# A change to a kernel

A Trainium2 kernel in raw Bass. Each change is traced through the code before it is run; then its result is given, and at the end why.

## The inputs

From the reference program:

~~~python
kernel_name = 'mk_metaformer_d1_conv_nchw768_r4_6ead0f'
~~~

The reference program's inputs, by name, type and shape:

~~~text
x: float32 [8, 192, 16, 16]
L0_conv_Wq: float32 [192, 192]
L0_conv_Wk: float32 [192, 192]
L0_conv_Wv: float32 [192, 192]
L0_conv_Wo_w: float32 [192, 192]
L0_conv_Wo_b: float32 [192]
L0_conv_rel_pos_bias: float32 [12, 225]
L0_conv_rel_coords: int32 [64, 64]
L0_ffn_Ws: float32 [192, 9]
L0_ffn_bs: float32 [9]
L0_ffn_W1: float32 [9, 192, 768]
L0_ffn_b1: float32 [9, 768]
L0_ffn_W2: float32 [9, 768, 192]
L0_ffn_b2: float32 [9, 192]
~~~

## The kernel

This version passes the check below. Parts that the changes do not touch are left out, as marked.

~~~python
from contextlib import ExitStack
import concourse.bass as bass
from concourse import mybir
F32 = mybir.dt.float32
F16 = mybir.dt.float16
I32 = mybir.dt.int32
U32 = mybir.dt.uint32
ALU = mybir.AluOpType
ACT = mybir.ActivationFunctionType
AX = mybir.AxisListType.X
B, C, IMG = 8, 192, 16
WS, NH = 8, 12
HD = C // NH
L = WS * WS
T = 128
NT = B * IMG * IMG // T
TPI = IMG * IMG // T
CH = 96
NE, FF = 9, 768
NF = FF // 128
NR = (NT * T + (NE - 1) * (T - 1)) // T
TBL = (2 * WS - 1) ** 2
TH = (TBL + 1) // 2
# ... lines 24 to 29 left out
VW = HD + 1
PASSES = ((0, 0), (0, 1), (1, 0))
SF = 64.0
S_SCALE = 1.0 / float(HD) ** 0.5
LC = C - 128
TAIL = 128 - LC
HW = C + LC
XW = HW + C + TAIL
# ... lines 38 to 43 stand in the diff
HI, MIX, BIAS, LO = range(4)
X_HI, X_MIX, X_LO, X_BIAS = range(4)
PACKED = ((HI, X_HI, 128), (LO, X_HI, 128), (HI, X_LO, 128), (MIX, X_MIX, 128), (BIAS, X_BIAS, KB))
def packed_transposes(pe, bank, rows, ident16):
    for block in range(4):
        mm = pe.transpose(bank[:, block, :], rows[:, block * 128:(block + 1) * 128], ident16[:, :])
    return mm
def to_windows(ap):
    return ap.rearrange("p (w i j) -> p i w j", w=2, j=WS)
# ... lines 53 to 60 stand in the diff
        def sbw(name, shape, dt):
            return whole.enter_context(nc.sbuf_tensor(name, shape, dt))
        def sem(name):
            return whole.enter_context(nc.semaphore(name))
        ident = sbw("ident", [128, 128], F32)
        ident16 = sbw("ident16", [128, 128], F16)
        ones16 = sbw("ones16", [128, 128], F16)
        w1s = sbw("w1s", [128, NE, 4, FF], F16)
        w1stage = sbw("w1stage", [128, 2, FF], F32)
        w2stage = sbw("w2stage", [128, NF, C], F32)
        b2s = sbw("b2s", [128, C], F16)
        pid = sbw("pid", [128, 1], F32)
        ohc = sbw("ohc", [128, T], F16)
        w2s = sbw("w2s", [128, NE, 2, NF, C], F16)
        x2 = sbw("x2", [128, NT, C], F32)
        xhl = sbw("xhl", [128, NT, XW], F16)
        xhT = sbw("xhT", [128, NT, 4, T], F16)
        lg = sbw("lg", [128, NT, NE], F32)
        tri = sbw("tri", [128, 128], F16)
        ltm = sbw("ltm", [128, NE, NE], F32)
        eio = sbw("eio", [128, NE], F32)
        kio = sbw("kio", [128, NT], F32)
        jio = sbw("jio", [128, NR], F32)
        pmax = sbw("pmax", [128, NT], F32)
        omp = sbw("omp", [128, NT], F32)
# ... lines 86 to 91 stand in the diff
def fused(nc, stage_1, stage_2, whole):
# ... lines 93 to 114 left out
    def _(pe):
        tile = stage_2["tensor"](pe)
        stage_1["tensor"](pe, tile)
        for n in range(DRAIN, LAST_TILE_STEP):
            tile(n)
def attention(nc, g):
# ... lines 121 to 127 stand in the diff
    mats = [g["Wq"], g["Wk"], g["Wv"], g["Wo_w"]]
# ... lines 129 to 133 left out
    HP = 32
    LG = L // 4
    with ExitStack() as ctx:
        def sb(name, shape, dt):
            return ctx.enter_context(nc.sbuf_tensor(name, shape, dt))
        def pb(name, cols, dt=F32):
            return g["whole"].enter_context(nc.psum_tensor(name, [128, cols], dt))
        def sem(name):
            return g["whole"].enter_context(nc.semaphore(name))
# ... lines 143 to 151 left out
        on = sb("on", [128, C], F32)
# ... lines 153 to 168 left out
        zeros = xhT[:, NT - 2:, :, :].rearrange("p t b n -> p (t b n)")[:, 0:FF]
# ... lines 170 to 189 left out
        p_x = pb("p_x", 512)
# ... lines 191 to 199 left out
        small_loaded = sem("small_loaded")
# ... lines 201 to 207 stand in the diff
        tails_ready = sem("tails_ready")
# ... lines 209 to 211 left out
        small_lo = sem("small_lo")
# ... lines 213 to 222 left out
        w1_hi = sem("w1_hi")
# ... lines 224 to 227 left out
        w1_lo = sem("w1_lo")
        w2_hi = sem("w2_hi")
        w2_lo = sem("w2_lo")
# ... lines 231 to 264 left out
        xh_lo = sem("xh_lo")
        xhT_mm = sem("xhT_mm")
# ... lines 267 to 287 stand in the diff
        def values(h):
            return p_v[h * L:(h + 1) * L, 0:C].rearrange("p (w n d) -> p w n d", w=2, n=NP)
        def score_cols(place):
            return slice(place * GW, (place + 1) * GW)
        def stages(step, program, functions, split):
            by_name = {f.__name__: f for f in functions}
            quarter = 2 * (step - FIRST_SPLIT)
            for name, lag in program:
                if name == "split":
# ... lines 297 to 302 stand in the diff
            names = [name for name, _ in PE_PROGRAM]
            lags = dict(PE_PROGRAM)
            n = t + lags[stage] - lags[other] + (names.index(other) < names.index(stage))
            return max(0, min(n, NT))
        def sync_part(sp):
            def packed(stage, weights, loaded):
                sp.dma_start(stage[:, HI, :], weights[0:128]).then_inc(loaded, 16)
# ... lines 310 to 346 left out
            for e in range(NE):
# ... lines 348 to 359 left out
                if e == 0:
                    sp.wait_ge(small_lo, 6)
                    sp.wait_ge(w1_zeroed, 16)
                    sp.dma_start(b1_rows.rearrange("a e f -> e a f"), b1hl).then_inc(b1_parked, 16)
                    sp.wait_ge(b1_parked, 16)
# ... lines 365 to 371 stand in the diff
        def gpsimd_part(pool):
            pool.memset(ident[:, :], 0.0).then_inc(consts0, 1)
            pool.memset(ident16[:, :], 0.0).then_inc(consts0, 1)
            pool.memset(tri[:, :], 1.0).then_inc(consts0, 1)
            pool.memset(mask8[:, :], 1.0).then_inc(consts0, 1)
            pool.memset(ltm[:, :, :], 1.0).then_inc(consts0, 1)
            pool.memset(zeros, 0.0).then_inc(consts0, 1)
# ... lines 379 to 400 left out
            pool.iota(jio[:, :], [[1, NR]], base=0, channel_multiplier=0,
                      allow_small_or_imprecise_dtypes=True).then_inc(consts0, 1)
            pool.iota(pid[:, :], [[0, 1]], base=0, channel_multiplier=1,
                      allow_small_or_imprecise_dtypes=True).then_inc(consts0, 1)
# ... lines 405 to 410 stand in the diff
                pool.tensor_tensor(s, s, mx[:, t % 2, :].unsqueeze(2).to_broadcast([128, NH, L]),
                                   ALU.subtract).then_inc(s_sub, 1)
            def inverse_deviation(t, ln, eps, ready, shifted, done):
                r = rstd[:, ln, t % 2:t % 2 + 1]
                pool.wait_ge(ready, t + 1)
                pool.tensor_scalar(r, mv[:, ln, t % 2, 1:2], eps, None, ALU.add).then_inc(shifted, 1)
# ... lines 417 to 426 left out
            def xh_low(t):
                pool.wait_ge(xh_hi, t + 1)
                pool.tensor_tensor(xhl[:, t, HW:HW + C], xhf[:, :], xhl[:, t, 0:C], ALU.subtract
                                   ).then_inc(xh_lo, 1)
            def split_low(e, k):
                if k < 2:
                    pool.wait_ge(w1_hi, 2 * e + k + 1)
                    c = slice(k * FF // 2, (k + 1) * FF // 2)
# ... lines 435 to 440 stand in the diff
                else:
                    r = slice((k - 2) * NF // 2, (k - 1) * NF // 2)
# ... lines 443 to 453 stand in the diff
                              .to_broadcast([128, HL * L])).then_inc(idx_loaded[i], 16)
            def keep_weights():
                for m, bank in enumerate((p_qk, p_v, p_t[0], p_t[1])):
                    act.wait_ge(wt_mm, m + 1)
                    by_half = bank[0:CH, 0:2 * C].rearrange("p (k o) -> p k o", k=2)
                    if m == 1:
                        act.activation(wT[:, :, C:C + RG], by_half[:, :, 128:C], ACT.Copy)
                        act.activation(wT[:, :, C + RG:2 * C], by_half[:, :, 0:128], ACT.Copy).then_inc(wt_kept, 1)
# ... lines 462 to 517 left out
            def keep_attendedT(t):
# ... lines 519 to 521 left out
                act.activation(oT[0:CH, :, :], p_n[0:CH, 0:2 * T].rearrange("p (k n) -> p k n", k=2),
                               ACT.Copy).then_inc(oT_ready, 1)
            def xh_high(t):
                act.wait_ge(xh_ready, t + 1)
                act.activation(xhl[:, t, C:HW], xhf[:, 128:C], ACT.Copy)
                act.activation(xhl[:, t, 0:C], xhf[:, :], ACT.Copy).then_inc(xh_hi, 1)
            def keep_xhT(t):
                act.wait_ge(xhT_mm, t + 1)
# ... lines 530 to 536 stand in the diff
            def split_high(e, k):
                if k < 2:
                    if k == 0:
                        act.wait_ge(w1_loaded, 16 * 3 * (e + 1))
                    c = slice(k * FF // 2, (k + 1) * FF // 2)
                    act.activation(w1stage[:, :, c], w1stage[:, :, c], ACT.Copy, scale=SF).then_inc(w1_scaled, 1)
# ... lines 543 to 566 left out
        def vector_part(dve, tile):
# ... lines 568 to 588 left out
            def small_weights():
                dve.wait_ge(small_hi, 4)
                dve.wait_ge(consts, 1)
                for lo, src, hi in (
                        (ws16[:, LO, :], wsr[:, HI, :], ws16[:, HI, :]),
                        (ws16[LC:128, MIX, :], wsr[LC:128, MIX, :], ws16[LC:128, MIX, :]),
                        (ws16[LC:LC + 1, BIAS, :], wsr[LC:LC + 1, BIAS, :], ws16[LC:LC + 1, BIAS, :]),
                        (b2s[ER:2 * ER, :], b2stage[ER:2 * ER, :], b2s[ER:2 * ER, :]),
                        (b1hl[:, 1, :], b1stage, b1hl[:, 0, :])):
                    dve.scalar_tensor_tensor(out=lo, in0=src, scalar=SF, in1=hi, op0=ALU.mult,
# ... lines 599 to 604 stand in the diff
            def one_hots():
                for i in range(2):
                    dve.wait_ge(away_ready, i + 1)
                    for k in range(2):
                        dve.tensor_scalar(hot[:, k, i * HL:(i + 1) * HL, :].rearrange("p l m -> p (l m)"),
                                          away[0:TH, i, :], float(k * TH), None, ALU.is_equal).then_inc(hot_ready, 1)
# ... lines 611 to 682 left out
            def xh(t):
                dve.wait_ge(rstd2, t + 1)
                if t >= 1:
                    dve.wait_ge(xh_hi, t)
                    dve.wait_ge(xh_lo, t)
                dve.scalar_tensor_tensor(out=xhf[:, :], in0=x2[:, t, :], scalar=mv[:, 1, t % 2, 0:1],
                                         in1=rstd[:, 1, t % 2:t % 2 + 1].to_broadcast([128, C]),
                                         op0=ALU.subtract, op1=ALU.mult).then_inc(xh_ready, 1)
# ... lines 691 to 696 stand in the diff
                    table_low()
                    more_constants()
                    tails()
# ... lines 700 to 706 stand in the diff
            pe.wait_ge(consts, 1)
            def transpose_weights():
                pe.wait_ge(watt_loaded, 16 * 4)
                for m, bank in enumerate((p_qk, p_v, p_t[0], p_t[1])):
                    for k in range(2):
                        for r in range(2):
                            mm = pe.transpose(bank[0:CH, k * C + r * CH:k * C + (r + 1) * CH],
# ... lines 714 to 733 left out
            def bank_read(stage, t, readers):
                for other, read, per_tile in readers:
                    n = ahead(stage, t, other)
                    if n >= 1:
                        pe.wait_ge(read, per_tile * n)
# ... lines 739 to 831 left out
            def output_projection(t):
                pe.wait_ge(oT_ready, t + 1)
                bank_read("output_projection", t, P_X_READ)
                for k in range(2):
                    mm = pe.matmul(p_x[:, 0:C], oT[0:CH + 1 - k, k, :], woT[0:CH + 1 - k, k, :],
                                   start=(k == 0), stop=(k == 1))
                mm.then_inc(wo_mm, 1)
            def xh_to_channels(t):
                pe.wait_ge(xh_lo, t + 1)
                bank_read("xh_to_channels", t, P_N_READ)
                if t == 0:
# ... lines 843 to 848 stand in the diff
                if t == 0:
                    pe.wait_ge(small_lo, 6)
                for n, (w, b, rows) in enumerate(PACKED):
                    mm = pe.matmul(p_x[:, 0:NE], xhT[0:rows, t, b, :], ws16[0:rows, w, :], start=(n == 0),
                                   stop=(n == len(PACKED) - 1))
                mm.then_inc(lg_mm, 1)
            P_X_READ = (("x_to_tokens", x_kept, 1), ("output_projection", x2_ready, 1), ("logits", lg_kept, 1))
            P_N_READ = (("normed_to_channels", xnT_ready, 1), ("attended_to_channels", oT_ready, 1),
                        ("xh_to_channels", xhT_ready, 1))
            P_V_READ = (("project_values", v_kept[0], 1), ("project_values", v_kept[1], 1), ("attend", o_norm, 1))
            for step in range(STEPS):
                if step == 1:
# ... lines 861 to 884 stand in the diff
    MIX_STEP = FIRST + NR + 3
    def common_at(t):
        return t if t < FIRST else t + NR
# ... lines 888 to 892 left out
        first = 3 * (step - MIX_STEP)
# ... lines 894 to 896 left out
    with ExitStack() as ctx:
        def sb(name, shape, dt):
            return ctx.enter_context(nc.sbuf_tensor(name, shape, dt))
        def sem(name):
            return g["whole"].enter_context(nc.semaphore(name))
        hf = sb("hf", [128, 2, 2, HF * T], F32)
# ... lines 903 to 914 stand in the diff
        tokT = sb("tokT", [128, YB, 4, T], F16)
        yo = sb("yo", [128, YB, C], F32)
        sel = w1stage[:, :, :].rearrange("p b f -> p (b f)")[:, 0:GB * C].rearrange("p (g c) -> p g c", g=GB)
# ... lines 918 to 920 left out
        p_y = [front["p_qk"], front["p_v"]]
        p_k = front["p_n"]
        p_f = [front["p_x"], p_k]
# ... lines 924 to 939 stand in the diff
        h_mm = [sem("h_mm0"), sem("h_mm1")]
# ... lines 941 to 945 left out
        y_stored = [sem(f"y_stored{i}") for i in range(YB)]
        gathered = [sem(f"gathered{i}") for i in range(GB)]
        mixed = sem("mixed")
        fin_mm = sem("fin_mm")
# ... lines 950 to 977 stand in the diff
            for t in range(NT):
                if t >= GB:
                    pool.wait_ge(mixed, t - GB + 1)
                pool.indirect_dma_start(out=sel[:, t % GB, :], out_offset=None, in_=ys,
                                        in_offset=bass.IndirectOffsetOnAxis(ap=row[:, t:t + 1], axis=0)
                                        ).then_inc(gathered[t % GB], 16)
        def sync_part(sp):
# ... lines 985 to 1000 stand in the diff
                             ).then_inc(out_stored[b % 2], 16)
            for i in range(2):
                sp.wait_ge(out_stored[i], 16 * B // 2)
        def scalar_part(act):
            def hidden(n):
                for h in range(2):
# ... lines 1007 to 1010 left out
                    act.activation(hp[:, n % 2, 0, HF * h:HF * h + HF, :],
                                   p_h[n % 2][h][:, 0:HF * T].rearrange("p (f t) -> p f t", f=HF), ACT.Gelu,
                                   scale=1.0 / SF).then_inc(h_hi[h], 1)
                    act.activation(hf[:, n % 2, h, :], p_h[n % 2][h][:, 0:HF * T], ACT.Gelu, scale=1.0 / SF
                                   ).then_inc(h_act[h], 1)
            def keep_result(t):
# ... lines 1017 to 1019 left out
                    act.wait_ge(out_stored[b % 2], 16 * (b // 2))
# ... lines 1021 to 1050 stand in the diff
        def vector_part(dve):
            links = [0]
            def link(ins):
                links[0] += 1
                ins.then_inc(chain, 1)
                dve.wait_ge(chain, links[0])
            def by_expert(column):
# ... lines 1058 to 1085 stand in the diff
                link(dve.tensor_reduce(tiles, above, AX, ALU.add))
                before = big[:, 0:NE * NE].rearrange("p (e k) -> p e k", e=NE)
# ... lines 1088 to 1101 stand in the diff
                link(dve.tensor_tensor(passed, end[:, 1:NE].unsqueeze(1).to_broadcast(chosen),
# ... lines 1103 to 1120 stand in the diff
                return e
            def weights_2(j, e):
                if j >= 2:
                    dve.wait_ge(y_mm, routed_at(j - 2) + 1)
                dve.tensor_copy(w2d[:, j % 2, :, :, :], w2s[:, e, :, :, :]).then_inc(w2_copied, 1)
# ... lines 1126 to 1151 left out
            def mix(t):
# ... lines 1153 to 1157 left out
                    dve.wait_ge(fin_mm, t - FB + 1)
# ... lines 1159 to 1180 stand in the diff
                    weights_2(j, e)
                for t in mixes(n):
                    mix(t)
            return tile
        def tensor_part(pe):
            def hidden(n):
                kind, i = TILES[n]
# ... lines 1188 to 1201 left out
                else:
                    pe.wait_ge(w1_copied, i + 1)
                    pe.wait_ge(tok_loaded[i % YB], 16 * (i // YB + 1))
                    w, xT = w1d[:, i % 2, :, :], tokT[:, i % YB, :, :]
                for f in range(NF):
                    for m, (a, b, rows) in enumerate(PACKED):
                        mm = pe.matmul(p_h[n % 2][f // HF][:, (f % HF) * T:(f % HF + 1) * T],
                                       w[0:rows, a, f * 128:(f + 1) * 128], xT[0:rows, b, :],
# ... lines 1210 to 1217 stand in the diff
                    pe.wait_ge(y_kept, n - 1)
                elif n == 1:
                    pe.wait_ge(front["o_norm"], NT)
                else:
                    pe.wait_ge(front["q_kept"], NT)
                    pe.wait_ge(front["kbd_ready"], NT)
                    pe.wait_ge(front["ohc_ready"], 1)
                if kind == "common":
                    w, chosen = w2s[:, 0, :, :, :], ohc[:, :]
                else:
# ... lines 1228 to 1230 left out
                    w, chosen = w2d[:, i % 2, :, :, :], ohe[:, i:i + 1].to_broadcast([128, T])
                y = p_y[n % 2][:, 0:C]
                pe.matmul(y, chosen, b2s[:, :], start=True, stop=False)
                for f in range(NF):
                    if f % HF == 0:
                        pe.wait_ge(h_lo[f // HF], n + 1)
                    for m, (a, b) in enumerate(PASSES):
# ... lines 1238 to 1253 stand in the diff
                    pe.wait_ge(fin_kept, t - 1)
                for k in range(2):
                    mm = pe.transpose(p_f[t % 2][0:CH, k * T:(k + 1) * T], fin[:, t % FB, k * CH:(k + 1) * CH],
# ... lines 1257 to 1262 stand in the diff
                if n < N:
# ... lines 1264 to 1275 left out
def kernel(**inputs):
# ... lines 1277 to 1282 left out
    for name in _INS:
        a = _np.ascontiguousarray(inputs[name])
        arrays[f"in_{name}_dram"] = a
        args.append(nc.dram_tensor(f"in_{name}_dram", a.shape, _mybir.dt.from_np(a.dtype), kind="ExternalInput").ap())
    for i, (shape, dtype) in enumerate(_OUTS):
        dt = _mybir.dt.from_np(_np.dtype(dtype))
        args.append(nc.dram_tensor(f"out_{i}_dram", shape, dt, kind="ExternalOutput").ap())
# ... lines 1290 to 1293 left out
~~~

## The check

Each version is built for the chip and then run in the instruction-level simulator with its race detector on. The run must end, and the outputs must be finite and agree with the reference within bounds. A version can fail by a data race, a semaphore race, a deadlock, NaN or inf, wrong values, a read of memory that it has not written, or a refusal by the build. The simulator fills memory that was never written with NaN and refuses most reads of bytes that still belong to an earlier tile.

## Change 1, to the kernel above

~~~diff
--- before.py
+++ after.py
@@ -38,6 +38,10 @@
 ONE = HW + C
 KB = LC + 2
 DRAIN = 5
+GROUP = 4
+ROUTE_STEP = 2 * GROUP + 3
+REG = (NT + 2) * T
+RANK = 2 * T
 DRAIN_STEP = NT + 2
 LAST_TILE_STEP = NT + NR + 2
 ER = 32
@@ -53,8 +57,8 @@
 def to_raster(ap):
     return ap.rearrange("p (i w j) -> p w i j", w=2, j=WS)
 def build(nc, x, Wq, Wk, Wv, Wo_w, Wo_b, rpb, rel, Ws, bs, W1, b1, W2, b2, out):
-    xs = nc.dram_tensor("sorted_tokens", ((NR + NT) * T, XW), F16, kind="Internal").ap()
-    ys = nc.dram_tensor("sorted_outputs", (NR * T, C), F32, kind="Internal").ap()
+    xs = nc.dram_tensor("sorted_tokens", (NE * REG, XW), F16, kind="Internal").ap()
+    ys = nc.dram_tensor("sorted_outputs", (NE * REG, C), F32, kind="Internal").ap()
     b1_rows = nc.dram_tensor("b1_rows", (2, NE, FF), F16, kind="Internal").ap()
     bias_by_head = nc.dram_tensor("bias_by_head", (NH, L, L), F32, kind="Internal").ap()
     with ExitStack() as whole:
@@ -86,6 +90,14 @@
         slot = sbw("slot", [128, NT], U32)
         row = sbw("row", [128, NT], U32)
         etile = sbw("etile", [1, NR], I32)
+        rtile = sbw("rtile", [1, NR], I32)
+        rpad = sbw("rpad", [1, NE], I32)
+        void = sbw("void", [128, XW], F16)
+        oh = sbw("oh", [128, NT, NE], F16)
+        cand = sbw("cand", [128, NT, NE], F32)
+        r16 = sbw("r16", [128, 4, NT], F32)
+        eio9 = sbw("eio9", [128, NE], F32)
+        base16 = sbw("base16", [128, NE], F16)
         stage_1 = attention(nc, locals())
         stage_2 = experts(nc, locals(), stage_1)
         fused(nc, stage_1, stage_2, whole)
@@ -121,7 +133,8 @@
     (ident, ident16, ones16, w1s, w2s,  x2, xhl, xhT, lg, tri, ltm, eio, kio, jio, xs) = (
         g[n] for n in ("ident", "ident16", "ones16", "w1s", "w2s", "x2", "xhl", "xhT",
                        "lg", "tri", "ltm", "eio", "kio", "jio", "xs"))
-    ohc = g["ohc"]
+    ohc, oh, cand, r16, eio9, base16, slot, void, ys = (
+        g[n] for n in ("ohc", "oh", "cand", "r16", "eio9", "base16", "slot", "void", "ys"))
     b2s, pid, w1stage, w2stage = (g[n] for n in ("b2s", "pid", "w1stage", "w2stage"))
     x, Wo_b, rpb, rel, Ws, bs, W1, b1, W2, b2 = (
         g[n] for n in ("x", "Wo_b", "rpb", "rel", "Ws", "bs", "W1", "b1", "W2", "b2"))
@@ -201,7 +214,7 @@
         tab_loaded = sem("tab_loaded")
         w1_loaded = sem("w1_loaded")
         w2_loaded = sem("w2_loaded")
-        xs_zeroed = sem("xs_zeroed")
+        y_zeroed = sem("y_zeroed")
         consts0 = sem("consts0")
         consts = sem("consts")
         dve_consts = sem("dve_consts")
@@ -267,21 +280,28 @@
         xhT_ready = sem("xhT_ready")
         lg_mm = sem("lg_mm")
         lg_kept = sem("lg_kept")
+        route_consts = sem("route_consts")
+        route_link = sem("route_link")
+        oh_ready = sem("oh_ready")
+        rank_mm = sem("rank_mm")
+        slots_ready = sem("slots_ready")
+        scattered = sem("scattered")
         PE_PROGRAM = (("x_to_tokens", 0), ("project_values", 1), ("weights_to_keys_1", 4),
                       ("output_projection", 5), ("xh_to_channels", 7), ("project", 1), ("scores", 2),
-                      ("attend", 4), ("logits", 7), ("normed_to_channels", 0),
+                      ("attend", 4), ("ranks", 0), ("logits", 7), ("normed_to_channels", 0),
                       ("weights_to_keys_0", 3), ("keep_busy", 1), ("attended_to_channels", 4))
+        ROUTING = ("choose", "ranks", "slots")
         ACT_PROGRAM = (("keep_x", 0), ("keep_attendedT", 5), ("keep_values_0", 1), ("split", 0),
                        ("keep_queries", 1), ("keep_xhT", 7), ("exponentials", 3), ("xh_high", 6), ("split", 0),
                        ("keep_normedT", 0), ("weightsT_0", 3))
-        DVE_PROGRAM = (("statistics_1", 0), ("keep_values_1", 1), ("weightsT_1", 4),
+        DVE_PROGRAM = (("statistics_1", 0), ("choose", 0), ("keep_values_1", 1), ("weightsT_1", 4),
                        ("residual", 5), ("xh", 6), ("normed", 0), ("head_blocks", 1), ("add_bias", 2),
-                       ("normalise", 4), ("keep_logits", 7), ("row_max", 2))
+                       ("normalise", 4), ("slots", 0), ("keep_logits", 7), ("row_max", 2))
         POOL_PROGRAM = (("rstd_1", 0), ("softmax_shift", 3), ("split", 0), ("rstd_2", 5), ("xh_low", 6),
-                        ("split", 0))
-        STEPS = NT + 1 + max(lag for program in (PE_PROGRAM, ACT_PROGRAM, DVE_PROGRAM, POOL_PROGRAM)
+                        ("split", 0), ("scatter", 3 * GROUP))
+        STEPS = NT + 1 + max(lag for program in (PE_PROGRAM, ACT_PROGRAM, DVE_PROGRAM)
                              for _, lag in program)
-        QUARTERS = 4 * (NE - 1)
+        QUARTERS = 4 * NE
         FIRST_SPLIT = 2
         STEPS = max(STEPS, FIRST_SPLIT + QUARTERS // 2)
         BIAS_BANKS = (p_s[:, 0:512], p_s[:, 512:1024])
@@ -297,6 +317,10 @@
                     if 0 <= quarter < QUARTERS:
                         split(quarter // 4, (0, 2, 1, 3)[quarter % 4])
                         quarter += 1
+                elif name in ROUTING:
+                    group, rest = divmod(step - ROUTE_STEP, GROUP)
+                    if rest == 0 and 0 <= group < NT // GROUP:
+                        by_name[name](group)
                 elif 0 <= step - lag < NT:
                     by_name[name](step - lag)
         def ahead(stage, t, other):
@@ -365,7 +389,7 @@
                     for half in range(2):
                         sp.dma_start(w1s[LC + half:LC + half + 1, :, BIAS, :], b1_rows[half:half + 1, :, :]
                                      ).then_inc(b1_stored, 16)
-            sp.wait_ge(xs_zeroed, 16)
+            sp.wait_ge(y_zeroed, 16)
             sp.wait_ge(b1_stored, 16 * 2)
             sp.wait_ge(w1_loaded, 16 * 3 * NE)
             sp.wait_ge(w2_loaded, 16 * NE)
@@ -405,6 +429,7 @@
             pool.memset(ltm[:, :, 0:1], 0.0).then_inc(consts0, 1)
             pool.wait_ge(consts0, 19)
             pool.memset(ones16[:, :], 1.0).then_inc(consts, 1)
+            issued = []
             def softmax_shift(t):
                 pool.wait_ge(s_max, t + 1)
                 s = sc[:, t % SB, :].rearrange("p (h m) -> p h m", h=NH)
@@ -435,6 +460,8 @@
                     pool.tensor_tensor(w1s[:, e, LO, c], w1stage[:, HI, c], w1s[:, e, HI, c], ALU.subtract
                                        ).then_inc(w1_low0, 1)
                     pool.wait_ge(w1_low0, 2 * e + k + 1)
+                    if issued:
+                        pool.wait_ge(scattered, 16 * len(issued))
                     mix = w1s[LC:128, e, MIX, c]
                     pool.tensor_tensor(mix, w1stage[LC:128, MIX, c], mix, ALU.subtract).then_inc(w1_lo, 1)
                     pool.wait_ge(w1_lo, 2 * e + k + 1)
@@ -443,11 +470,19 @@
                     pool.wait_ge(w2_hi, 2 * e + k - 1)
                     pool.tensor_tensor(w2s[:, e, 1, r, :], w2stage[:, r, :], w2s[:, e, 0, r, :], ALU.subtract
                                        ).then_inc(w2_lo, 1)
+            def scatter(t):
+                pool.wait_ge(slots_ready, t // GROUP + 1)
+                pool.wait_ge(xh_lo, t + 1)
+                pool.indirect_dma_start(out=xs, out_offset=bass.IndirectOffsetOnAxis(ap=slot[:, t:t + 1], axis=0),
+                                        in_=xhl[:, t, :], in_offset=None
+                                        ).then_inc(scattered, 16)
+                issued.append(t)
             for step in range(STEPS):
                 if step == 4:
-                    pool.dma_start(xs[0:NR * T, :].rearrange("(j p) c -> p j c", p=T),
-                                   zeros[:, 0:XW].unsqueeze(1).to_broadcast([128, NR, XW])).then_inc(xs_zeroed, 16)
-                stages(step, POOL_PROGRAM, (rstd_1, softmax_shift, rstd_2, xh_low), split_low)
+                    pool.dma_start(ys[0:1, :], zeros[0:1, 0:2 * C].bitcast(F32)).then_inc(y_zeroed, 16)
+                stages(step, POOL_PROGRAM, (rstd_1, softmax_shift, rstd_2, xh_low, scatter), split_low)
+            for t in range(STEPS - 3 * GROUP, NT):
+                scatter(t)
         def scalar_part(act, tile):
             for i in range(2):
                 act.dma_start(idx[i], rel.rearrange("l m -> (l m)")[i * HL * L:(i + 1) * HL * L].unsqueeze(0)
@@ -530,7 +565,7 @@
                 if t == B1_TILE:
                     act.wait_ge(b1_stored, 16 * 2)
                 if t == NT - 2:
-                    act.wait_ge(xs_zeroed, 16)
+                    act.wait_ge(y_zeroed, 16)
                     act.wait_ge(w1_zeroed, 16)
                 act.activation(xhT[:, t, :, :], p_n[:, 0:2 * T].bitcast(F16).rearrange("p (b n) -> p b n", b=4),
                                ACT.Copy).then_inc(xhT_ready, 1)
@@ -599,6 +634,11 @@
                                              op1=ALU.subtract).then_inc(small_lo, 1)
                 dve.tensor_scalar(pid[ER:2 * ER, :], pid[ER:2 * ER, :], float(-ER), None, ALU.add
                                   ).then_inc(pid_ready, 1)
+                dve.tensor_scalar(eio9[:, :], eio[:, :], float(-NE), None, ALU.add).then_inc(route_consts, 1)
+                dve.memset(base16[:, :], 0.0).then_inc(route_consts, 1)
+                dve.memset(void[:, :], 0.0).then_inc(route_consts, 1)
+                dve.wait_ge(route_consts, 3)
+                dve.tensor_scalar(base16[0:1, :], eio[0:1, :], float(REG), None, ALU.mult).then_inc(route_consts, 1)
                 dve.wait_ge(pid_ready, 1)
                 dve.tensor_scalar(ohc[:, :], pid[:, 0:1].to_broadcast([128, T]), 0.0, None, ALU.is_equal
                                   ).then_inc(ohc_ready, 1)
@@ -691,6 +731,38 @@
             def keep_logits(t):
                 dve.wait_ge(lg_mm, t + 1)
                 dve.tensor_scalar(lg[:, t, :], p_x[:, 0:NE], 1.0 / SF, None, ALU.mult).then_inc(lg_kept, 1)
+            links = [0]
+            def link(ins):
+                links[0] += 1
+                ins.then_inc(route_link, 1)
+                dve.wait_ge(route_link, links[0])
+            def of_group(group):
+                return slice(group * GROUP, (group + 1) * GROUP)
+            def by_expert(column):
+                return column.unsqueeze(2).to_broadcast([128, GROUP, NE])
+            def over_tiles(row):
+                return row.unsqueeze(1).to_broadcast([128, GROUP, NE])
+            def choose(group):
+                ts = of_group(group)
+                top, expert = r16[:, 0, ts], r16[:, 2, ts]
+                dve.wait_ge(lg_kept, GROUP * (group + 1))
+                dve.wait_ge(route_consts, 4)
+                link(dve.tensor_reduce(top, lg[:, ts, :], AX, ALU.max))
+                link(dve.tensor_tensor(lg[:, ts, :], lg[:, ts, :], by_expert(top), ALU.subtract))
+                link(dve.scalar_tensor_tensor(out=cand[:, ts, :], in0=lg[:, ts, :], scalar=0.0,
+                                              in1=over_tiles(eio9[:, :]), op0=ALU.is_ge, op1=ALU.mult))
+                link(dve.tensor_reduce(expert, cand[:, ts, :], AX, ALU.min))
+                dve.tensor_tensor(oh[:, ts, :], over_tiles(eio9[:, :]), by_expert(expert), ALU.is_equal
+                                  ).then_inc(oh_ready, 1)
+            def slots(group):
+                ts = of_group(group)
+                dve.wait_ge(rank_mm, group + 1)
+                dve.wait_ge(lg_mm, min(ROUTE_STEP + GROUP * group - 6, NT))
+                link(dve.tensor_tensor(cand[:, ts, :],
+                                       p_x[:, RANK:RANK + GROUP * NE].rearrange("p (t e) -> p t e", e=NE),
+                                       oh[:, ts, :], ALU.mult))
+                link(dve.tensor_reduce(r16[:, 3, ts], cand[:, ts, :], AX, ALU.add))
+                dve.tensor_copy(slot[:, ts], r16[:, 3, ts]).then_inc(slots_ready, 1)
             one_hots()
             for step in range(STEPS):
                 if step == 1:
@@ -700,7 +772,7 @@
                 if step == 3:
                     small_weights()
                 stages(step, DVE_PROGRAM, (statistics_1, normed, head_blocks, keep_values_1, add_bias, row_max,
-                                           weightsT_1, normalise, residual, xh, keep_logits), None)
+                                           weightsT_1, normalise, residual, xh, keep_logits, choose, slots), None)
                 if 0 <= step - DRAIN_STEP < DRAIN:
                     tile(step - DRAIN_STEP)
         def tensor_part(pe, tile):
@@ -843,6 +915,20 @@
                     pe.wait_ge(tails_ready, 2)
                 bank = p_n[:, 0:2 * T].bitcast(F16).rearrange("p (b n) -> p b n", b=4)
                 packed_transposes(pe, bank, xhl[:, t, :], ident16).then_inc(xhT_mm, 1)
+            def ranks(group):
+                pe.wait_ge(oh_ready, group + 1)
+                bank_read("logits", ROUTE_STEP + GROUP * group - 7, P_X_READ)
+                ts = slice(group * GROUP, (group + 1) * GROUP)
+                bank = p_x[:, RANK:RANK + GROUP * NE].rearrange("p (t e) -> p t e", e=NE)
+                pe.matmul(bank, tri[:, :], oh[:, ts, :], start=True, stop=False, skip_group_check=True)
+                for d in range(1, GROUP):
+                    pe.matmul(bank[:, d:GROUP, :], ones16[:, :], oh[:, group * GROUP:(group + 1) * GROUP - d, :],
+                              start=False, stop=False, skip_group_check=True)
+                for t in range(group * GROUP):
+                    pe.matmul(bank, ones16[:, :], oh[:, t, :].unsqueeze(1).to_broadcast([128, GROUP, NE]),
+                              start=False, stop=False, skip_group_check=True)
+                pe.matmul(bank, ones16[:, :], base16[:, :].unsqueeze(1).to_broadcast([128, GROUP, NE]),
+                          start=False, stop=True, skip_group_check=True).then_inc(rank_mm, 1)
             def logits(t):
                 pe.wait_ge(xhT_ready, t + 1)
                 bank_read("logits", t, P_X_READ)
@@ -861,24 +947,26 @@
                     transpose_weights()
                 stages(step, PE_PROGRAM, (x_to_tokens, normed_to_channels, project, project_values, scores,
                                           weights_to_keys_0, weights_to_keys_1, attend, keep_busy, attended_to_channels,
-                                          output_projection, xh_to_channels, logits), None)
+                                          output_projection, xh_to_channels, logits, ranks), None)
                 if 0 <= step - DRAIN_STEP < DRAIN:
                     tile(step - DRAIN_STEP)
         return dict(sync=sync_part, gpsimd=gpsimd_part, scalar=scalar_part, vector=vector_part, tensor=tensor_part,
                     p_x=p_x, p_n=p_n, p_qk=p_qk, p_v=p_v, p_s=p_s, p_t=p_t, xhT_ready=xhT_ready, lg_kept=lg_kept,
                     w1_hi=w1_hi, w1_lo=w1_lo, w2_hi=w2_hi, w2_lo=w2_lo, b1_stored=b1_stored, ohc_ready=ohc_ready,
                     s_biased=s_biased, pT_kept=pT_kept, o_norm=o_norm, q_kept=q_kept, kbd_ready=kbd_ready,
-                    w1_loaded=w1_loaded, w2_loaded=w2_loaded, xh_lo=xh_lo, small_lo=small_lo)
+                    oh_ready=oh_ready, slots_ready=slots_ready, scattered=scattered)
 def experts(nc, g, front):
     (ident, ident16, ones16, w1s, w2s,  x2, xhl, xhT, lg, tri, ltm, eio, kio, jio, pmax, omp, slot, etile, xs,
      ys, out) = (
         g[n] for n in ("ident", "ident16", "ones16", "w1s", "w2s", "x2", "xhl", "xhT",
                        "lg", "tri", "ltm", "eio", "kio", "jio", "pmax", "omp", "slot", "etile", "xs", "ys", "out"))
     ohc = g["ohc"]
+    LAST_ROW = (NE - 1) * REG + NT * T
+    oh, cand, r16, rtile, rpad, void = (g[n] for n in ("oh", "cand", "r16", "rtile", "rpad", "void"))
     b2s, pid, w1stage, w2stage, row = (g[n] for n in ("b2s", "pid", "w1stage", "w2stage", "row"))
     HF = NF // 2
     YB, GB, FB = 4, 7, 4
-    FIRST = DRAIN + 6
+    FIRST = DRAIN + 4
     TILES = ([("common", t) for t in range(FIRST)] + [("routed", j) for j in range(NR)]
              + [("common", t) for t in range(FIRST, NT)])
     N = len(TILES)
@@ -903,12 +991,9 @@
         hp = sb("hp", [128, 2, 2, NF, T], F16)
         y0 = sb("y0", [128, DRAIN, C], F32)
         ex = sb("ex", [128, NT, NE], F32)
-        cand = sb("cand", [128, NT, NE], F32)
-        oh = sb("oh", [128, NT, NE], F16)
         big = sb("big", [128, NE * NR], F32)
-        r16 = sb("r16", [128, 4, NT], F32)
-        cnt = sb("cnt", [128, 4, NE], F32)
-        ejf = sb("ejf", [128, 2, NR], F32)
+        cnt = sb("cnt", [128, 5, NE], F32)
+        ejf = sb("ejf", [128, 5, NR], F32)
         w1d = sb("w1d", [128, 2, 4, FF], F16)
         w2d = sb("w2d", [128, 2, 2, NF, C], F16)
         ohe = sb("ohe", [128, NR], F16)
@@ -924,16 +1009,13 @@
         chain = sem("chain")
         ex_in = sem("ex_in")
         ex_out = sem("ex_out")
-        oh_ready = sem("oh_ready")
-        rank_mm = sem("rank_mm")
-        slots_ready = sem("slots_ready")
+        count_mm = sem("count_mm")
         rows_ready = sem("rows_ready")
+        rtile_ready = sem("rtile_ready")
+        rpad_ready = sem("rpad_ready")
+        padded = sem("padded")
         ohe_ready = sem("ohe_ready")
-        last_scaled = sem("last_scaled")
-        last_hi = sem("last_hi")
-        last_lo = sem("last_lo")
         y0_added = sem("y0_added")
-        scattered = sem("scattered")
         tok_loaded = [sem(f"tok_loaded{i}") for i in range(YB)]
         w1_copied = sem("w1_copied")
         w2_copied = sem("w2_copied")
@@ -950,28 +1032,6 @@
         fin_kept = sem("fin_kept")
         out_stored = [sem("out_stored0"), sem("out_stored1")]
         def gpsimd_part(pool):
-            e = NE - 1
-            def last_expert(half):
-                c = slice(half * FF // 2, (half + 1) * FF // 2)
-                r = slice(half * NF // 2, (half + 1) * NF // 2)
-                pool.wait_ge(last_hi, 2 * half + 2)
-                pool.tensor_tensor(w1s[:, e, LO, c], w1stage[:, HI, c], w1s[:, e, HI, c], ALU.subtract
-                                   ).then_inc(last_lo, 1)
-                pool.tensor_tensor(w2s[:, e, 1, r, :], w2stage[:, r, :], w2s[:, e, 0, r, :], ALU.subtract
-                                   ).then_inc(last_lo, 1)
-                pool.wait_ge(last_lo, 3 * half + 2)
-                if half == 1:
-                    pool.wait_ge(scattered, 16 * NT)
-                mix = w1s[LC:128, e, MIX, c]
-                pool.tensor_tensor(mix, w1stage[LC:128, MIX, c], mix, ALU.subtract).then_inc(last_lo, 1)
-                pool.wait_ge(last_lo, 3 * half + 3)
-            last_expert(0)
-            pool.wait_ge(slots_ready, 1)
-            for t in range(NT):
-                pool.indirect_dma_start(out=xs, out_offset=bass.IndirectOffsetOnAxis(ap=slot[:, t:t + 1], axis=0),
-                                        in_=xhl[:, t, :], in_offset=None
-                                        ).then_inc(scattered, 16)
-            last_expert(1)
             for i in range(YB):
                 pool.wait_ge(y_stored[i], 16 * len(range(i, NR, YB)))
             pool.wait_ge(rows_ready, 1)
@@ -985,16 +1045,25 @@
             def load(j):
                 if j >= YB:
                     sp.wait_ge(h_mm[1], routed_at(j - YB) + 1)
-                sp.dma_start(tokT[:, j % YB, :, :], xs[j * T:(j + 1) * T, :], transpose=True
+                r = sp.value_load(rtile[0:1, j:j + 1], min_val=0, max_val=LAST_ROW)
+                sp.dma_start(tokT[:, j % YB, :, :], xs[bass.ds(r, T), :], transpose=True
                              ).then_inc(tok_loaded[j % YB], 16)
-            sp.wait_ge(scattered, 16 * NT)
+            sp.wait_ge(rpad_ready, 1)
+            for e in range(1, NE):
+                r = sp.value_load(rpad[0:1, e:e + 1], min_val=0, max_val=LAST_ROW)
+                sp.dma_start(xs[bass.ds(r, T), :], void[:, :]).then_inc(padded, 16)
+            sp.dma_start(xs[bass.ds(r + T, T), :], void[:, :]).then_inc(padded, 16)
+            sp.wait_ge(rtile_ready, 1)
+            sp.wait_ge(padded, 16 * NE)
+            sp.wait_ge(front["scattered"], 16 * NT)
             for j in range(YB):
                 load(j)
             for j in range(NR):
                 if j + YB < NR:
                     load(j + YB)
                 sp.wait_ge(y_kept, routed_at(j) + 1)
-                sp.dma_start(ys[j * T:(j + 1) * T, :], yo[:, j % YB, :]).then_inc(y_stored[j % YB], 16)
+                r = sp.value_load(rtile[0:1, j:j + 1], min_val=0, max_val=LAST_ROW)
+                sp.dma_start(ys[bass.ds(r, T), :], yo[:, j % YB, :]).then_inc(y_stored[j % YB], 16)
             for b in range(B):
                 sp.wait_ge(fin_kept, TPI * (b + 1))
                 sp.dma_start(out[b].rearrange("(k c) i j -> c k (i j)", k=2), outc[:, b % 2, :, :]
@@ -1021,30 +1090,12 @@
                 act.activation(outc[:, b % 2, :, (t % TPI) * T:(t % TPI + 1) * T],
                                p_f[t % 2][0:CH, 0:2 * T].rearrange("p (k n) -> p k n", k=2), ACT.Copy
                                ).then_inc(fin_kept, 1)
-            def last_expert(half):
-                e = NE - 1
-                c = slice(half * FF // 2, (half + 1) * FF // 2)
-                if half == 0:
-                    act.wait_ge(front["w1_loaded"], 16 * 3 * NE)
-                    act.wait_ge(front["w2_loaded"], 16 * NE)
-                act.activation(w1stage[:, :, c], w1stage[:, :, c], ACT.Copy, scale=SF).then_inc(last_scaled, 1)
-                act.wait_ge(last_scaled, 2 * half + 1)
-                act.activation(w1s[0:LC, e, BIAS, c], w1stage[0:LC, MIX, c], ACT.Copy)
-                act.activation(w1s[:, e, HI:MIX + 1, c], w1stage[:, :, c], ACT.Copy).then_inc(last_hi, 1)
-                r = slice(half * NF // 2, (half + 1) * NF // 2)
-                act.activation(w2stage[:, r, :], w2stage[:, r, :], ACT.Copy, scale=SF).then_inc(last_scaled, 1)
-                act.wait_ge(last_scaled, 2 * half + 2)
-                act.activation(w2s[:, e, 0, r, :], w2stage[:, r, :], ACT.Copy).then_inc(last_hi, 1)
             def tile(n):
                 if n == DRAIN:
                     act.wait_ge(ex_in, 1)
                     act.activation(ex[:, :, :], ex[:, :, :], ACT.Exp).then_inc(ex_out, 1)
-                if n == DRAIN:
-                    last_expert(0)
                 if n < N:
                     hidden(n)
-                if n == DRAIN + 2:
-                    last_expert(1)
                 for t in mixes(n - 1):
                     keep_result(t)
             return tile
@@ -1058,28 +1109,21 @@
                 return column.unsqueeze(2).to_broadcast([128, NT, NE])
             def over_tiles(row):
                 return row.unsqueeze(1).to_broadcast([128, NT, NE])
-            top, total, expert, slotf = (r16[:, i, :] for i in range(4))
-            def choose_experts():
-                dve.wait_ge(front["lg_kept"], NT)
-                link(dve.tensor_reduce(top, lg[:, :, :], AX, ALU.max))
-                link(dve.tensor_tensor(lg[:, :, :], lg[:, :, :], by_expert(top), ALU.subtract))
-                dve.tensor_copy(ex[:, :, :], lg[:, :, :]).then_inc(ex_in, 1)
-                link(dve.tensor_scalar(cand[:, :, :], lg[:, :, :], 0.0, float(NE), ALU.is_lt, ALU.mult))
-                link(dve.tensor_tensor(cand[:, :, :], cand[:, :, :], over_tiles(eio[:, :]), ALU.add))
-                link(dve.tensor_reduce(expert, cand[:, :, :], AX, ALU.min))
-                dve.tensor_tensor(oh[:, :, :], over_tiles(eio[:, :]), by_expert(expert), ALU.is_equal
-                                  ).then_inc(oh_ready, 1)
+            total, expert, slotf = (r16[:, i, :] for i in (1, 2, 3))
             def probabilities():
                 dve.wait_ge(ex_out, 1)
                 link(dve.tensor_reduce(total, ex[:, :, :], AX, ALU.add))
                 link(dve.reciprocal(total, total))
-                link(dve.scalar_tensor_tensor(out=pmax[:, :], in0=expert, scalar=0.0, in1=total, op0=ALU.is_gt,
+                link(dve.scalar_tensor_tensor(out=pmax[:, :], in0=expert, scalar=float(-NE), in1=total, op0=ALU.is_gt,
                                               op1=ALU.mult))
                 link(dve.tensor_scalar(omp[:, :], pmax[:, :], -1.0 / SF, 1.0 / SF, ALU.mult, ALU.add))
             count, tiles, first, end = (cnt[:, i, :] for i in range(4))
-            def slots():
-                dve.wait_ge(rank_mm, 1)
-                link(dve.tensor_copy(count, p_f[0][:, 0:NE]))
+            spare = cnt[:, 4, 0:1]
+            def tile_counts():
+                dve.wait_ge(count_mm, 1)
+                link(dve.tensor_copy(count, p_k[:, 0:NE]))
+                dve.scalar_tensor_tensor(out=rpad[:, :], in0=eio[0:1, :], scalar=float(REG), in1=count[0:1, :],
+                                         op0=ALU.mult, op1=ALU.add).then_inc(rpad_ready, 1)
                 above = big[:, 0:NE * NT].rearrange("p (e k) -> p e k", e=NE)
                 link(dve.tensor_tensor(above, count.unsqueeze(2).to_broadcast([128, NE, NT]),
                                        kio[:, :].unsqueeze(1).to_broadcast([128, NE, NT]), ALU.is_gt))
@@ -1088,14 +1132,7 @@
                 link(dve.tensor_tensor(before, tiles.unsqueeze(1).to_broadcast([128, NE, NE]), ltm[:, :, :], ALU.mult))
                 link(dve.tensor_reduce(first, before, AX, ALU.add))
                 link(dve.tensor_tensor(end, first, tiles, ALU.add))
-                link(dve.memset(first[:, 0:1], float(NR)))
-                link(dve.tensor_scalar(first, first, float(T), None, ALU.mult))
-                link(dve.tensor_tensor(cand[:, :, :], p_k[:, 0:NT * NE].rearrange("p (t e) -> p t e", e=NE),
-                                       over_tiles(first), ALU.add))
-                link(dve.tensor_tensor(cand[:, :, :], cand[:, :, :], oh[:, :, :], ALU.mult))
-                link(dve.tensor_reduce(slotf, cand[:, :, :], AX, ALU.add))
-                dve.tensor_copy(slot[:, :], slotf).then_inc(slots_ready, 1)
-                dve.tensor_scalar(row[:, :], slotf, float(NR * T - 1), None, ALU.min).then_inc(rows_ready, 1)
+                link(dve.tensor_scalar(spare, tiles[:, NE - 1:NE], float(T), float((NE - 1) * REG), ALU.mult, ALU.add))
             def tile_experts():
                 chosen = [128, NR, NE - 1]
                 passed = big[:, 0:NR * (NE - 1)].rearrange("p (j e) -> p j e", e=NE - 1)
@@ -1103,18 +1140,27 @@
                                        jio[:, :].unsqueeze(2).to_broadcast(chosen), ALU.is_le))
                 link(dve.tensor_reduce(ejf[:, 0, :], passed, AX, ALU.add))
                 link(dve.tensor_scalar(ejf[:, 1, :], ejf[:, 0, :], 1.0, float(NE - 1), ALU.add, ALU.min))
+                dve.tensor_scalar(ohe[:, :], ejf[:, 1, :], pid[:, 0:1], None, ALU.is_equal).then_inc(ohe_ready, 1)
                 link(dve.tensor_copy(etile[:, :], ejf[0:1, 1, :]))
-                dve.tensor_scalar(ohe[:, :], ejf[:, 1, :], pid[:, 0:1], None, ALU.is_equal).then_inc(ohe_ready, 1)
+                link(dve.tensor_tensor(passed, passed, tiles[:, 1:NE].unsqueeze(1).to_broadcast(chosen), ALU.mult))
+                link(dve.tensor_reduce(ejf[:, 2, :], passed, AX, ALU.add))
+                link(dve.tensor_tensor(ejf[:, 2, :], jio[:, :], ejf[:, 2, :], ALU.subtract))
+                link(dve.tensor_scalar(ejf[:, 3, :], ejf[:, 1, :], float(REG), None, ALU.mult))
+                link(dve.scalar_tensor_tensor(out=ejf[:, 4, :], in0=ejf[:, 2, :], scalar=float(T), in1=ejf[:, 3, :],
+                                              op0=ALU.mult, op1=ALU.add))
+                dve.tensor_scalar(rtile[:, :], ejf[0:1, 4, :], spare[0:1, :], None, ALU.min
+                                  ).then_inc(rtile_ready, 1)
+            def gather_rows():
+                dve.scalar_tensor_tensor(out=row[:, :], in0=expert, scalar=float(-NE), in1=slotf, op0=ALU.is_gt,
+                                         op1=ALU.mult).then_inc(rows_ready, 1)
             def weights_1(j):
                 if j == 0:
                     dve.wait_ge(front["b1_stored"], 16 * 2)
-                    dve.wait_ge(front["w1_hi"], 2 * (NE - 1))
-                    dve.wait_ge(front["w1_lo"], 2 * (NE - 1))
-                    dve.wait_ge(front["w2_hi"], 2 * (NE - 1))
-                    dve.wait_ge(front["w2_lo"], 2 * (NE - 1))
+                    dve.wait_ge(front["w1_hi"], 2 * NE)
+                    dve.wait_ge(front["w1_lo"], 2 * NE)
+                    dve.wait_ge(front["w2_hi"], 2 * NE)
+                    dve.wait_ge(front["w2_lo"], 2 * NE)
                 e = dve.value_load(etile[0:1, j:j + 1], min_val=0, max_val=NE - 1)
-                if j == 0:
-                    dve.wait_ge(last_lo, 6)
                 if j >= 2:
                     dve.wait_ge(h_mm[1], routed_at(j - 2) + 1)
                 dve.tensor_copy(w1d[:, j % 2, :, :], w1s[:, e, :, :]).then_inc(w1_copied, 1)
@@ -1159,22 +1205,24 @@
                 dve.scalar_tensor_tensor(out=fin[:, t % FB, :], in0=sel[:, t % GB, :], scalar=pmax[:, t:t + 1],
                                          in1=x2[:, t, :], op0=ALU.mult, op1=ALU.add).then_inc(mixed, 1)
             def tile(n):
-                if n == DRAIN:
-                    choose_experts()
-                    probabilities()
                 if n > N:
                     return
+                if n == DRAIN:
+                    dve.tensor_copy(ex[:, :, :], lg[:, :, :]).then_inc(ex_in, 1)
                 j = next_routed(n)
                 if j is not None:
                     e = weights_1(j)
-                if n == DRAIN:
-                    slots()
                 if n < N:
                     hidden_lo(n)
                 if n == DRAIN + 1:
-                    tile_experts()
+                    probabilities()
                 if n >= 1:
                     keep_y(n - 1)
+                if n == DRAIN:
+                    tile_counts()
+                    tile_experts()
+                if n == DRAIN + 3:
+                    gather_rows()
                 if 0 <= n - DRAIN - 2 < DRAIN:
                     add_early(n - DRAIN - 2)
                 if j is not None:
@@ -1210,8 +1258,6 @@
                                        start=(m == 0), stop=(m == len(PACKED) - 1))
                     if f % HF == HF - 1:
                         mm.then_inc(h_mm[f // HF], 1)
-                    if n == DRAIN and f == HF - 1:
-                        ranks()
             def outputs(n):
                 kind, i = TILES[n]
                 if n >= 2:
@@ -1238,16 +1284,11 @@
                         mm = pe.matmul(y, hp[:, n % 2, a, f, :], w[:, b, f, :], start=False,
                                        stop=(f == NF - 1 and m == 2))
                 mm.then_inc(y_mm, 1)
-            def ranks():
-                pe.wait_ge(oh_ready, 1)
-                flat = oh[:, :, :].rearrange("p t e -> p (t e)")
-                pe.matmul(p_k[:, 0:NT * NE], tri[:, :], flat, start=True, stop=False, skip_group_check=True)
-                for d in range(1, NT):
-                    pe.matmul(p_k[:, d * NE:NT * NE], ones16[:, :], flat[:, 0:(NT - d) * NE], start=False,
-                              stop=(d == NT - 1), skip_group_check=True)
+            def counts():
+                pe.wait_ge(front["oh_ready"], NT // GROUP)
                 for t in range(NT):
-                    mm = pe.matmul(p_f[0][:, 0:NE], ones16[:, :], oh[:, t, :], start=(t == 0), stop=(t == NT - 1))
-                mm.then_inc(rank_mm, 1)
+                    mm = pe.matmul(p_k[:, 0:NE], ones16[:, :], oh[:, t, :], start=(t == 0), stop=(t == NT - 1))
+                mm.then_inc(count_mm, 1)
             def result_to_channels(t):
                 pe.wait_ge(mixed, t + 1)
                 if t >= 2:
@@ -1257,6 +1298,8 @@
                                       ident[:, :])
                 mm.then_inc(fin_mm, 1)
             def tile(n):
+                if n == DRAIN:
+                    counts()
                 if n < N:
                     hidden(n)
                 results = list(mixes(n - 1))
~~~

### Trace

1. Hunks in order.
- Constants: GROUP=4, ROUTE_STEP=11, REG=18·128=2304, RANK=256. NT=16, NR=23.
- xs and ys grow to 9·2304=20736 rows.
- New or moved SBUF: rtile, rpad, void, oh, cand, r16, eio9, base16. xs_zeroed becomes y_zeroed.
- Programs gain choose, ranks, slots and scatter. QUARTERS is 36.
- Pool: scatter, a `scattered` wait in split_low, and only ys row 0 is zeroed.
- DVE: route constants, choose(group), slots(group). PE: ranks(group) in p_x columns 256..291.
- Experts: FIRST 11→9, last_expert removed, dynamic xs/ys addresses from rtile, void padding, counts() in p_k, gather_rows.

2. Step counts. The largest lag in the PE, ACT and DVE programs is 7, so STEPS=24. Splits run in steps 2..19 and cover quarters 0..35, which is all nine experts. Routing fires at steps 11, 15, 19 and 23 for groups 0..3. scatter(t) runs at t+12, giving t=0..11, and the tail `range(STEPS - 3 * GROUP, NT)` gives 12..15. Each tile is scattered once.

3. Does choose deadlock? choose(0) at step 11 waits lg_kept≥4, and keep_logits(3) ran at step 10. choose(3) at step 23 waits 16, and keep_logits(15) ran at step 22. It also waits route_consts≥4, made in step 3. DVE waits only on its own earlier work there.

4. Is ranks safe in p_x? At step 11, bank_read("logits", 4) waits x_kept 4+7+1=12, x2_ready 4+7-5+1=7 and lg_kept 4. All earlier p_x contents are read. The DVE residual for tile 6 precedes slots, and its producer output_projection(6) precedes ranks, so no cycle forms. The first rank matmul starts and covers all 36 columns; the later ones accumulate. No other group is open in the bank at that point.

5. Does logits(4), next on PE, collide with the slots read? slots waits lg_mm≥min(5,16)=5, so logits(4) is finished. The next p_x writer is x_to_tokens(12), which waits lg_kept 12-7=5, and keep_logits(4) follows the linked slots read. At step 20 output_projection(15) waits lg_kept 13, from step 19 after slots(2). Group 3 waits min(17,16)=16 and has no following front writer. The keep_busy body is left out, and P_X_READ does not list it.

6. Routing arithmetic. eio9 is e-9; the mask product is negative only for maxima, and the min takes the lowest e. base16 holds e·2304=9e·256, exact in F16 up to 18432, with one nonzero row, so the ones matmul adds it once. For d=1..3 the shifted oh tiles add earlier tiles of the group, and the second loop adds earlier groups. The slot is e·2304+rank. The `is_gt -9` test marks expert≥1 correctly.

7. Is every xs row that is read written? For expert e, real rows end at count and `rpad` is e·REG+count. The void DMA writes 128 rows there, which reaches ceil(count/128)·128. Expert 8 gets a second void tile, so its spare tile is written. The highest end is 8·2304+2048+256=20736, exactly the tensor size. void itself is finished, by `dve.wait_ge(route_consts, 3)`, long before rpad_ready.

8. Do the void writes conflict with scatters in flight? SP waits only rpad_ready before them. Scattered rows lie below count and void rows at or above it, so the bytes are disjoint. Loads wait padded 16·9 and scattered 16·16.

9. counts() writes p_n. It waits oh_ready 4, which follows lg_kept 16, which follows logits(15) with xhT_ready 16. The bank is therefore read. DVE reads it after count_mm.

10. Last-expert removal. The waits last_lo 6 and w1_loaded go; weights_1(0) now waits w1_hi, w1_lo, w2_hi and w2_lo at 18 each. split_high(8) still waits w1_loaded 16·3·9. The dropped dictionary entries might be used in left-out lines; that cannot be settled here. rtile is waited through rtile_ready, and etile is linked.

11. rtile by hand. For a real j it is e·REG+T·(j - tiles of passed experts), unique per j. For j≥end[8] all eight are passed, e clamps to 8, and ejf2 = j-end[8]. The address is 8·REG+T·(j-end[8]), clamped by `ALU.min` to spare=8·REG+T·tiles[8]. Surplus tiles thus first repeat expert 8's own tiles, then all land on spare.

12. Example: about 227 tokens per expert gives roughly 18 used tiles and tiles[8]=2. Then j=18 and 19 rewrite the rows of j=16 and 17, and j=20, 21, 22 all write spare. The values repeat, since expert 8 is applied to the same rows or to zeros, so numbers stay right. NR is a worst-case bound, so surplus tiles are expected; the actual counts are not printed.

13. What orders those ys stores? SP executes `sp.wait_ge(y_kept, routed_at(j) + 1)` and then `sp.dma_start(ys[bass.ds(r, T), :], ...).then_inc(y_stored[j % YB], 16)`. y_kept for j+1 says the result is in yo, not that store j landed. A buffer-reuse wait on yo, if present in the left-out lines, covers j-4 only, as YB=4. Stores at distance 1 (spare) or 2 (repeat) have no completion wait between them. The Trainium skill's DMA page says two DMAs through the same engine are not ordered and that the completion semaphore is the ordering available. Before the change `ys[j*T:(j+1)*T]` made all stores disjoint; now write-write overlap in DRAM is open.

14. Other reads of ys: the pool waits all y_stored before gathering, and row 0 comes from y_zeroed. Row 0 lies in region 0, which no routed store touches.

15. Space grows by about 1 KiB for void plus small tensors, while oh, cand and r16 move; the total cannot be formed. SP now does 54 value_loads; how registers are bounded is not stated.

16. Weighing: the on-chip handshakes close. The one open fault is overlapping ys stores of surplus tiles without a completion wait. It is met whenever there are two surplus tiles and expert 8 has fewer than four. Values would agree, so it shows only if the detector resolves register addresses and does not count one queue as ordered. The forecast is a DRAM data race, with real room for a pass.

Verdict before the run: it fails with a data race (chance of passing: 46 in 100).

### Result

The version failed with a data race.

~~~text
RaceCondition: Single-core race (core 0)
WRITE(sorted_outputs) without proper synchronization with prior op WRITE(sorted_outputs) that updates y_stored3 to 64, but this WRITE only waited on y_stored3 >= 48. Both are SDMA packets (numbered per (queue, engine) ring, over the whole run, in the order their producers registered them): prior is packets on HWDGE queue of SP (qSPDynamicHW) engines 0,1,2,3,4,5,6,7,8,9,10,11,12,13,14,15 (#115 on engine 0); current is packets on HWDGE queue of SP (qSPDynamicHW) engines 0,1,2,3,4,5,6,7,8,9,10,11,12,13,14,15 (#121 on engine 0): same ring (engine 0), but no packet from #115 up to (not including) # [cut]
Prior Instruction I-830 :  SP DMACopy out=[dt.float32@sorted_outputs_set:R[SP_tmp_828][[192, 128], [1, 192]], R64[SP_bcreg1_lo:SP_bcreg1_hi]] in=[dt.float32@yo_set+576:[[768, 128], [1, 192]], R64[SP_bcreg1_lo:SP_bcreg1_hi]] queue=qSPDynamicHW mode=Copy oob_is_err=True cce_op=AluOpType.bypass single_packet=False ant_dge_precooked=True  update:S[y_stored3]+=16
Current Instruction I-920 :  SP DMACopy out=[dt.float32@sorted_outputs_set:R[SP_tmp_918][[192, 128], [1, 192]], R64[SP_bcreg1_lo:SP_bcreg1_hi]] in=[dt.float32@yo_set+384:[[768, 128], [1, 192]], R64[SP_bcreg1_lo:SP_bcreg1_hi]] queue=qSPDynamicHW mode=Copy oob_is_err=True cce_op=AluOpType.bypass single_packet=False ant_dge_precooked=True  update:S[y_stored2]+=16
~~~

## Trying a fix

Step 13 found this. `y_stored3` at 64 is the store of j=15, and its 48 is j=11's. The cut message's current write, on `y_stored2`, fits j=18, which repeats expert 8's first tile. Each store needs its predecessor's completion, since the repeat distance is known only at run time.

~~~diff
--- before.py
+++ after.py
@@ -1063,4 +1063,6 @@
                     load(j + YB)
                 sp.wait_ge(y_kept, routed_at(j) + 1)
+                if j >= 1:
+                    sp.wait_ge(y_stored[(j - 1) % YB], 16 * ((j - 1) // YB + 1))
                 r = sp.value_load(rtile[0:1, j:j + 1], min_val=0, max_val=LAST_ROW)
                 sp.dma_start(ys[bass.ds(r, T), :], yo[:, j % YB, :]).then_inc(y_stored[j % YB], 16)
~~~

SP now waits for store j-1 before issuing store j, so by induction every earlier store has landed, whatever rows repeat. The next increment of the awaited semaphore comes from store j+3, issued after the wait, so no semaphore race arises. The awaited store is already issued, so no cycle forms. No memory is added. The void writes occupy disjoint rows and preceded the failure. What remains is a hidden fault in the final gather or the values. Chance of passing: 87 in 100.

The patched version passed the check.

The run confirms that waiting for each predecessor's completion orders the overlapping stores; the patched version was not run on a chip. It is a cure, since it supplies the missing order and keeps the computed addresses, grouped routing and scatters. It gives up the overlap between all successive `ys` stores, also where real tiles write disjoint rows. "repeats expert 8's first tile" is likely, not shown: the counts are not printed. No other printed place needs the wait.

## Why change 1 failed

The deciding rule comes from the Trainium skill's page "DMA: Bandwidth & Descriptors": writes of one ring are not ordered, and only the full completion count shows that a store has landed. Before the change, the fixed slices of `ys` kept all stores disjoint.

By the code, both stores carry the same values (same rows, expert and arithmetic), and Pool waits for every store before gathering. Either landing order gives the same bytes, so only the checker objects; the chip was not run.

The trace in hindsight. Steps 11 and 13 decided it.

Step 13, "distance 1 (spare) or 2 (repeat)": the repeat distance is tiles[8]; 2 belongs only to step 12's invented counts, and the reported pair is likely 3 apart.

Step 12, "about 227 tokens per expert gives roughly 18 used tiles": `ltm[:, :, 0:1]` is set to 0, so expert 0's tiles are not counted. Two tiles for each of experts 1 to 8 make 16 used tiles, so by those counts the surplus would start at j = 16.

Step 16's condition is enough for an overlap but is not the only one: one surplus tile suffices when tiles[8] is 1 to 3. With four or more, `spare` still collides once surplus tiles reach tiles[8] + 2.

The first result settles step 16's doubt: the checker resolves register addresses and does not treat two overlapping writes of one queue as ordered. The reported wait agrees with the reuse wait that step 13 guessed from left-out lines. Step 10 left the dropped dictionary entries open; the failing version was built and ran as far as these stores, and the patched version passed without them.

To carry over. When a store's fixed tile address becomes a computed one, work out the addresses of clamped or surplus iterations. Any two that coincide need the earlier DMA known complete before the later one is issued, here by its full completion count, even on one queue and even with equal data.
